# Deeper weight staging, with the pad rows and the list-table constants moved into reused SBUF

A Trainium2 kernel in raw Bass, reviewed for correctness before it was run.

## The reference

~~~python
import numpy as np
import jax
import jax.numpy as jnp
def _softmax(x, axis=-1):
    return jax.nn.softmax(x, axis=axis)
def _gelu(x):
    return jax.nn.gelu(x, approximate=True)
def _silu(x):
    return jax.nn.silu(x)
def _sigmoid(x):
    return jax.nn.sigmoid(x)
def _layernorm(x, axis=-1, eps=1e-05):
    m = jnp.mean(x, axis=axis, keepdims=True)
    v = jnp.var(x, axis=axis, keepdims=True)
    return (x - m) / jnp.sqrt(v + eps)
def _scatter_add(tgt, idx, src, axis=0):
    return tgt.at[idx].add(src)
def _segment_sum(src, seg, n):
    return jax.ops.segment_sum(src, seg, n)
kernel_name = 'mk_pixart_resid_d1_seqx_r4_7c2d63'
def setup_inputs(seed: int=0):
    np.random.seed(seed)
    _w = jnp.asarray
    def _rec_inputs():
        import jax
        import jax.numpy as jnp
        _rk = jax.random.key(seed)
        x = -0.0002928 + 1 * jax.random.normal(jax.random.fold_in(_rk, 1), (2, 1024, 256), jnp.float32)
        _lenS = 1024 - jax.random.randint(jax.random.fold_in(_rk, 7), (2,), 0, max(1, 1024 // 4) + 1, jnp.int32)
        _lenS2 = 77 - jax.random.randint(jax.random.fold_in(_rk, 8), (2,), 0, max(1, 77 // 4) + 1, jnp.int32)
        _ctx_1024P = jax.random.normal(jax.random.fold_in(_rk, 11), (2, 16, 256), jnp.float32)
        _ctx_1024c = jax.random.dirichlet(jax.random.fold_in(_rk, 511), 0.3 * jnp.ones((16,), jnp.float32), (2, 77))
        _ctx_1024t = jnp.einsum('bsk,bkd->bsd', _ctx_1024c, _ctx_1024P)
        _ctx_1024t = _ctx_1024t * jax.lax.rsqrt(jnp.mean(jnp.square(_ctx_1024t)) + 1e-12) * 0.953939
        ctx_1024 = -1.39393e-06 + 0.999914 * (_ctx_1024t + 0.3 * jax.random.normal(jax.random.fold_in(_rk, 611), (2, 77, 256), jnp.float32))
        condB_tau = jax.random.uniform(jax.random.fold_in(_rk, 12), (2,), jnp.float32, 0.0, 1.23395)
        fside_BxS2_0 = -0.00205293 + 0.99739 * jax.random.normal(jax.random.fold_in(_rk, 13), (2, 77), jnp.float32)
        return (x, ctx_1024, condB_tau, fside_BxS2_0)
    x, ctx_1024, condB_tau, fside_BxS2_0 = _rec_inputs()
    def _L0_xcond_setup():
        import jax, jax.numpy as jnp
        import numpy as np
        B, S, D, H = (2, 512, 256, 16)
        DK = D // H
        def _split_heads(x):
            b, s, _ = x.shape
            return x.reshape(b, s, H, DK).transpose(0, 2, 1, 3)
        key = jax.random.key(seed)
        ks = jax.random.split(key, 14)
        inp = {'query': jax.random.normal(ks[0], (B, S, D), jnp.float32), 'key': jax.random.normal(ks[1], (B, S, D), jnp.float32), 'value': jax.random.normal(ks[2], (B, S, D), jnp.float32), 'tau': jax.random.uniform(ks[3], (B, 1), jnp.float32, 0.5, 1.5), 'delta': jax.random.normal(ks[4], (B, S), jnp.float32)}
        sc = 1.0 / np.sqrt(D)
        for i, name in enumerate(['q', 'k', 'v', 'o']):
            inp[f'W{name}'] = jax.random.normal(ks[5 + 2 * i], (D, D), jnp.float32) * sc
            inp[f'b{name}'] = jax.random.normal(ks[6 + 2 * i], (D,), jnp.float32) * 0.01
        return inp
    _L0_xcond_all = _L0_xcond_setup()
    _L0_xcond_in = {k: v for k, v in _L0_xcond_all.items() if k in ('Wq', 'bq', 'Wk', 'bk', 'Wv', 'bv', 'Wo', 'bo')}
    del _L0_xcond_all
    def _L0_ffn_setup():
        import jax, jax.numpy as jnp
        import numpy as np
        E = 8
        K = 2
        D = 256
        key = jax.random.key(seed)
        k0, k1, k2, k3 = jax.random.split(key, 4)
        x = jax.random.normal(k0, (2, 512, D), dtype=jnp.float32)
        gate_w = jax.random.normal(k1, (D, E), dtype=jnp.float32) * 0.02
        fc_w = jax.random.normal(k2, (E, D, 4 * D), dtype=jnp.float32) * 0.02
        proj_w = jax.random.normal(k3, (E, 4 * D, D), dtype=jnp.float32) * 0.02
        return {'x': x, 'gate_w': gate_w, 'fc_w': fc_w, 'proj_w': proj_w}
    _L0_ffn_all = _L0_ffn_setup()
    _L0_ffn_in = {k: v for k, v in _L0_ffn_all.items() if k in ('gate_w', 'fc_w', 'proj_w')}
    del _L0_ffn_all
    return {'x': x, 'ctx_1024': ctx_1024, 'condB_tau': condB_tau, 'fside_BxS2_0': fside_BxS2_0, 'L0_xcond_Wq': _L0_xcond_in['Wq'], 'L0_xcond_bq': _L0_xcond_in['bq'], 'L0_xcond_Wk': _L0_xcond_in['Wk'], 'L0_xcond_bk': _L0_xcond_in['bk'], 'L0_xcond_Wv': _L0_xcond_in['Wv'], 'L0_xcond_bv': _L0_xcond_in['bv'], 'L0_xcond_Wo': _L0_xcond_in['Wo'], 'L0_xcond_bo': _L0_xcond_in['bo'], 'L0_ffn_gate_w': _L0_ffn_in['gate_w'], 'L0_ffn_fc_w': _L0_ffn_in['fc_w'], 'L0_ffn_proj_w': _L0_ffn_in['proj_w']}
def reference(x, ctx_1024, condB_tau, fside_BxS2_0, L0_xcond_Wq, L0_xcond_bq, L0_xcond_Wk, L0_xcond_bk, L0_xcond_Wv, L0_xcond_bv, L0_xcond_Wo, L0_xcond_bo, L0_ffn_gate_w, L0_ffn_fc_w, L0_ffn_proj_w):
    import jax
    import jax.numpy as jnp
    def _L0_xcond_ref(query, key, value, tau, delta, Wq, bq, Wk, bk, Wv, bv, Wo, bo):
        import jax, jax.numpy as jnp
        import numpy as np
        B, S, D, H = (2, 512, 256, 16)
        DK = D // H
        def _split_heads(x):
            b, s, _ = x.shape
            return x.reshape(b, s, H, DK).transpose(0, 2, 1, 3)
        q = _split_heads(query @ Wq.T + bq)
        k = _split_heads(key @ Wk.T + bk)
        v = _split_heads(value @ Wv.T + bv)
        scores = jnp.einsum('bhqd,bhkd->bhqk', q, k)
        scores = scores * tau[:, :, None, None] + delta[:, None, None, :]
        scores = scores / jnp.sqrt(jnp.asarray(DK, scores.dtype))
        p_attn = jax.nn.softmax(scores, axis=-1)
        x = jnp.einsum('bhqk,bhkd->bhqd', p_attn, v)
        x = x.transpose(0, 2, 1, 3).reshape(query.shape[0], -1, H * DK)
        return x @ Wo.T + bo
    def _L0_ffn_ref(x, gate_w, fc_w, proj_w):
        import jax, jax.numpy as jnp
        import numpy as np
        E = 8
        K = 2
        D = 256
        orig_shape = x.shape
        d = orig_shape[-1]
        xt = x.reshape(-1, d)
        gates = jax.nn.softmax(xt @ gate_w, axis=-1)
        top_v, top_i = jax.lax.top_k(gates, K)
        top_v = top_v / jnp.sum(top_v, axis=-1, keepdims=True)
        h = jnp.einsum('nd,edf->enf', xt, fc_w)
        h = jax.nn.gelu(h, approximate=False)
        eo = jnp.einsum('enf,efd->end', h, proj_w)
        eo_nt = jnp.swapaxes(eo, 0, 1)
        sel = jnp.take_along_axis(eo_nt, top_i[:, :, None], axis=1)
        out = jnp.sum(sel * top_v[:, :, None], axis=1)
        return out.reshape(orig_shape)
    x = x + _L0_xcond_ref(_layernorm(x, axis=-1), ctx_1024, ctx_1024, condB_tau[:, None], fside_BxS2_0, L0_xcond_Wq, L0_xcond_bq, L0_xcond_Wk, L0_xcond_bk, L0_xcond_Wv, L0_xcond_bv, L0_xcond_Wo, L0_xcond_bo)
    x = x + _L0_ffn_ref(_layernorm(x, axis=-1), L0_ffn_gate_w, L0_ffn_fc_w, L0_ffn_proj_w)
    return x
_drawn_inputs = setup_inputs
def setup_inputs(seed=0):
    import zlib
    import numpy as np
    out = dict(_drawn_inputs(seed))
    spreads = {}
    factors = {'fside_BxS2_0': 2.922,
     'L0_xcond_bq': 51.714,
     'L0_xcond_bk': 64.0,
     'L0_xcond_bv': 5.152,
     'L0_xcond_bo': 6.132}
    for name, (base, spread) in spreads.items():
        noise = np.random.default_rng([zlib.crc32(name.encode()), seed]).standard_normal(out[name].shape)
        drawn = base * np.exp(spread * noise) if base else spread * noise
        out[name] = jnp.asarray(drawn.astype(out[name].dtype))
    for name, factor in factors.items():
        out[name] = (out[name] * factor).astype(out[name].dtype)
    return out
~~~

## The kernel before

This version passed the check below.

Parts that the change does not touch are left out, as marked.

~~~python
from contextlib import ExitStack
import concourse.bass as bass
from concourse import mybir
F32 = mybir.dt.float32
F16 = mybir.dt.float16
BF16 = mybir.dt.bfloat16
I32 = mybir.dt.int32
U32 = mybir.dt.uint32
ALU = mybir.AluOpType
ACT = mybir.ActivationFunctionType
AX = mybir.AxisListType
P = 128
LN_EPS = 1e-5
W_SCALE = 64.0
H = 16
LIST_TILE = 256
LIST_PAD = LIST_TILE
class Chain:
    def __init__(self, eng, sem, base=0):
        self.eng, self.sem, self.base, self.n = eng, sem, base, 0
    def __call__(self, ins):
        self.n += 1
        ins.then_inc(self.sem, 1)
        self.eng.wait_ge(self.sem, self.base + self.n)
def settle(eng, passed):
    eng.sem_inc(passed, 1)
def wait(eng, sem, value):
    if not isinstance(value, int) or value > 0:
        eng.wait_ge(sem, value)
def build(nc, x, ctx_in, tau, fside, Wq, bq, Wk, bk, Wv, bv, Wo, bo, gate_w, fc_w, proj_w, out):
    B, S, D = x.shape
    KV = ctx_in.shape[1]
    E, _, F = fc_w.shape
    DK = D // H
    N = B * S
    T = 4
    BLK = T * P
    NBLK = N // BLK
    HALVES = S // BLK
    KD = D // P
    NG = H // 4
    U = NG * T
    CAP = N + LIST_PAD
    NT = (2 * N + E * (LIST_TILE - 1)) // LIST_TILE
    DUMMY = E * CAP
    ROW = D + 2
    SUB = LIST_TILE // P
    NP = F // (2 * P)
    WE = 2 * KD * F
    MAXT = N // LIST_TILE
    CH = 512
    assert (KD, DK, SUB, F // P, NBLK) == (2, 16, 2, 8, B * HALVES) and 2 * E * 4 * CH == NBLK * U * CH
    assert E * KD * F * 2 == NBLK * U * CH
    lists = nc.dram_tensor("lists", (E * CAP + LIST_TILE, ROW), F32, kind="Internal").ap()
    with ExitStack() as es:
        def sb(name, shape, dt=F32):
            return es.enter_context(nc.sbuf_tensor(name, shape, dt))
        def sem(name):
            return es.enter_context(nc.semaphore(name))
        ps = es.enter_context(nc.psum_tensor("ps", [P, 8, 512], F32))
        SCORE, PROBT, OUTB, SUMB, ODD = [0, 1], [4, 5], 6, 7, [2, 3]
        HID, YB, XB = [0, 1, 2, 3], [4, 5], [6, 7]
        ident = sb("ident", [P, P])
        tri = sb("tri", [P, P], BF16)
        ones_bf = sb("ones_bf", [P, P], BF16)
        head_mask = sb("head_mask", [P, 2, 4])
        iota_e = sb("iota_e", [P, E])
        pad_rows = sb("pad_rows", [P, SUB, ROW])
        fcw = sb("fcw", [P, E * WE], F16)
        prw = sb("prw", [P, E * WE], F16)
        gate = sb("gate", [P, KD, E])
        wqT = sb("wqT", [P, KD, D])
        woT = sb("woT", [P, KD, D])
        bq_sb = sb("bq_sb", [P, KD])
        bk_sb = sb("bk_sb", [P, KD])
        bo_sb = sb("bo_sb", [P, D])
        tau4 = sb("tau4", [P, B])
        w_stage = sb("w_stage", [P, 2, CH])
        kT = sb("kT", [P, KD, B, KV])
        v = sb("v", [KV, B, D])
        kbd = sb("kbd", [P, KD, 2, 4, KV])
        vpad = sb("vpad", [KV, H, 2 * DK])
        ones_pad = sb("ones_pad", [KV, 2, 2 * DK])
        dparts = sb("dparts", [3, B, KV], BF16)
        tau_cur = sb("tau_cur", [P, 1])
        bq_cur = sb("bq_cur", [P, KD])
        x_in = sb("x_in", [P, T, D])
        x1 = sb("x1", [P, T, D])
        xnT = sb("xnT", [P, 2, KD, BLK])
        qT = sb("qT", [P, KD, BLK])
# ... lines 91 to 93 left out
        arena = sb("arena", [P, 4096])
        rows = sb("rows", [P, T, 2, ROW])
        stats = sb("stats", [P, T, 6])
        mv = sb("mv", [P, T, 2])
# ... lines 98 to 100 left out
        which = sb("which", [P, 2, T])
        chosen = sb("chosen", [P, 2, T, E])
        chosen_bf = sb("chosen_bf", [P, T, E], BF16)
        place_t = sb("place_t", [P, T, E])
        place = sb("place", [P, E])
        list_base = sb("list_base", [1, E])
        pos = sb("pos", [P, 2, T], I32)
        tw = sb("tw", [P, 4, T])
        row_no = sb("row_no", [P, T])
        tab_j = sb("tab_j", [1, E, MAXT])
        tab_t = sb("tab_t", [1, NT, E])
        tile_row = sb("tile_row", [1, NT], I32)
        tile_w = sb("tile_w", [1, NT], I32)
        pad_at = sb("pad_at", [1, E], I32)
        y_row = sb("y_row", [P, 2, SUB], I32)
        y_scale = sb("y_scale", [P, 2, SUB])
        w_nat = arena[:, 0:2048].rearrange("p (w m d) -> p w m d", w=4, m=KD)
        wkvT = arena[:, 2048:3072].rearrange("p (w k d) -> p w k d", w=2, k=KD)
        ctx_nat = arena[0:KV, 3072:3584].rearrange("p (b d) -> p b d", b=B)
        ctxT = arena[:, 3584:3584 + KD * B * KV].rearrange("p (k n) -> p k n", k=KD)
        bv_sb = attnT[0:KV, 0, 0:D]
        d_row = attnT[0:1, 1, 0:B * KV]
        d_rest = qT[0:1, :, 0:B * KV]
        d_bf = qT[0:1, 0, 256:512].bitcast(BF16)
        d_bf3 = xnT[0:1, 0, 0, 0:256].bitcast(BF16)[:, 0:3 * B * KV]
        probsT = arena[0:KV, :].rearrange("p (s j n) -> p s j n", s=2, j=4)
        h16 = arena[:, 0:2048].bitcast(F16).rearrange("p (s c n) -> p s c n", s=4, c=2)
        h32 = arena[:, 2048:3072].rearrange("p (s n) -> p s n", s=2)
        xT16 = arena[:, 3072:4096].bitcast(F16).rearrange("p (s c n) -> p s c n", s=2, c=2)
        x_list = rows[:, 0:2, :, :]
        tab_w = xnT[0:1, 0, :, :].rearrange("p k n -> p (k n)")[:, 0:3 * NT * E].rearrange("p (w t e) -> p w t e", w=3, e=E)
        tab_r = qT[0:1, 0, 0:2 * NT].rearrange("p (r t) -> p r t", r=2)
        tab_s = qT[0:1, 0, 64:64 + 6 * E].rearrange("p (s e) -> p s e", e=E)
        tab_jw = qT[0:1, 0, 128:128 + E * MAXT].rearrange("p (e j) -> p e j", e=E)
        y = x_in[:, :, :].rearrange("p (s h) d -> p s h d", s=2)
        ctx_loaded, w_loaded, b_loaded, f_loaded = sem("ctx_loaded"), sem("w_loaded"), sem("b_loaded"), sem("f_loaded")
        x_loaded = sem("x_loaded")
        stage_loaded = [sem("stage_loaded0"), sem("stage_loaded1")]
        out_stored = sem("out_stored")
        consts_ready = sem("consts_ready")
        setup_pe, setup_act, setup_dve = sem("setup_pe"), sem("setup_act"), sem("setup_dve")
        d_split, d_moved = sem("d_split"), sem("d_moved")
        keys_ready, values_ready, x_bias_added = sem("keys_ready"), sem("values_ready"), sem("x_bias_added")
        pool_chain, dve_setup, dve_tab = sem("pool_chain"), sem("dve_setup"), sem("dve_tab")
        dve_chain = [sem(f"dve_chain{i}") for i in range(3)]
        hid_high, pool_passed, dve_passed, sp_passed = sem("hid_high"), sem("pool_passed"), sem("dve_passed"), sem("sp_passed")
        xn_ready, tau_ready, res_loaded = sem("xn_ready"), sem("tau_ready"), sem("res_loaded")
        xT_made, xT_copied, q_made, q_ready = sem("xT_made"), sem("xT_copied"), sem("q_made"), sem("q_ready")
        scores_made, shifted, probs_ready = sem("scores_made"), sem("shifted"), sem("probs_ready")
        pT_made, pT_copied, pv_made, attn_ready = sem("pT_made"), sem("pT_copied"), sem("pv_made"), sem("attn_ready")
        o_made, x1_ready = sem("o_made"), sem("x1_ready")
        rows_ready, rows_copied, logits_made = sem("rows_ready"), sem("rows_copied"), sem("logits_made")
        gap_ready, exp_ready, chosen_ready, ranks_made = sem("gap_ready"), sem("exp_ready"), sem("chosen_ready"), sem("ranks_made")
        pos_ready, scattered, rows_free = sem("pos_ready"), sem("scattered"), sem("rows_free")
        w_high, w_rest = sem("w_high"), sem("w_rest")
        tables_ready, pads_written = sem("tables_ready"), sem("pads_written")
        list_loaded = [sem("list_loaded0"), sem("list_loaded1")]
        lx_made, lx_high, lx_rest = sem("lx_made"), sem("lx_high"), sem("lx_rest")
        hid_made, gelu_ready, hid_split, y_made, y_ready = (
            sem("hid_made"), sem("gelu_ready"), sem("hid_split"), sem("y_made"), sem("y_ready"))
        y_added, taken, adds_before = sem("y_added"), sem("taken"), sem("adds_before")
        def chunks_at(u):
            first = u - 3 + sum(d < u for d in (4, 8, 12))
            return [] if u < 3 else [first, first + 1] if u in (4, 8, 12) else [first]
        def stage_dram(e, g, t):
            if g % 2 == 0:
                k, half = divmod(t, 2)
                return fc_w[bass.ds(e, 1), k * P:(k + 1) * P, half * CH:(half + 1) * CH].rearrange("e p n -> p (e n)")
            return proj_w[bass.ds(e, 1), 2 * t * P:(2 * t + 2) * P, :].rearrange("e (h p) n -> p (e h) n", p=P)
        def stage_sb(u, g):
            s = w_stage[:, u % 2, :]
            return s if g % 2 == 0 else s.rearrange("p (h n) -> p h n", h=2)
        def split_dst(e, g, t, part):
            if g % 2 == 0:
                k, half = divmod(t, 2)
                return fcw[:, bass.ds(e * WE + (2 * k + part) * F + half * CH, CH)]
            w = prw[:, :].rearrange("p (f c n) -> p f c n", c=2, n=D)
            return w[:, bass.ds(e * (F // P) + 2 * t, 2), part, :]
        block = es.enter_context(nc.Block())
        @block.sync
        def _(sp):
# ... lines 182 to 184 left out
            sp.dma_start(d_row, fside.rearrange("(a b) k -> a (b k)", a=1)).then_inc(f_loaded, 16)
            sp.dma_start(bk_sb[:], bk.rearrange("(m p) -> p m", p=P), allow_slow_non_contiguous=True).then_inc(b_loaded, 16)
            sp.dma_start(bq_sb[:], bq.rearrange("(m p) -> p m", p=P), allow_slow_non_contiguous=True).then_inc(b_loaded, 16)
            sp.dma_start(bv_sb, bv.rearrange("(a d) -> a d", a=1).to_broadcast([KV, D])).then_inc(b_loaded, 16)
            sp.dma_start(bo_sb[:], bo.rearrange("(a d) -> a d", a=1).to_broadcast([P, D])).then_inc(b_loaded, 16)
            sp.dma_start(tau4[:], tau.rearrange("(a b) -> a b", a=1).to_broadcast([P, B])).then_inc(b_loaded, 16)
            sp.dma_start(gate[:], gate_w.rearrange("(k p) e -> p k e", p=P)).then_inc(b_loaded, 16)
            x_blk0 = x.rearrange("b s d -> (b s) d")[0:BLK, :].rearrange("(t p) d -> p t d", p=P)
            sp.dma_start(x_in[:], x_blk0).then_inc(x_loaded, 16)
            sp.wait_ge(consts_ready, 1)
            sp.dma_start(out[N:N + LIST_PAD, :].rearrange("(h p) d -> p h d", p=P), pad_rows[:, :, 0:D]).then_inc(out_stored, 16)
            sp.dma_start(lists[DUMMY:DUMMY + LIST_TILE, :].rearrange("(h p) r -> p h r", p=P), pad_rows[:]).then_inc(pads_written, 16)
            x_rows = x.rearrange("b s d -> (b s) d")
            def load_block(dst, k, loaded):
                sp.dma_start(dst[:], x_rows[bass.ds(k * BLK, BLK), :].rearrange("(t p) d -> p t d", p=P)).then_inc(loaded, 16)
            def store_x1(k):
                sp.wait_ge(x1_ready, k + 1)
                sp.dma_start(out[bass.ds(k * BLK, BLK), :].rearrange("(t p) d -> p t d", p=P), x1[:]).then_inc(out_stored, 16)
            def body(k, post=True, pre=True):
                if pre:
                    sp.wait_ge(q_made, KD * k + 1)
                    load_block(x_in, k + 1, x_loaded)
                for c in range(U):
                    g, t = divmod(c, T)
                    wait(sp, w_rest, U * k + c - 1)
                    sp.dma_start(stage_sb(c, g), stage_dram(2 * k + g // 2, g, t)).then_inc(stage_loaded[c % 2], 16)
                    if post and c == 0:
                        sp.wait_ge(q_made, KD * (k + 1))
                        settle(sp, sp_passed)
                        sp.wait_ge(out_stored, 16 * k)
                        load_block(x1, k - 1, res_loaded)
                    if post and c == 8:
                        store_x1(k - 1)
            body(0, post=False)
            with sp.Fori(1, NBLK - 1) as k:
                body(k)
            body(NBLK - 1, pre=False)
            sp.wait_ge(rows_ready, NBLK - 1)
            sp.wait_ge(out_stored, 16 * NBLK)
            load_block(x1, NBLK - 1, res_loaded)
            store_x1(NBLK - 1)
            sp.wait_ge(tables_ready, 1)
            for e in range(E):
                at = sp.value_load(pad_at[0:1, e:e + 1], min_val=e * CAP, max_val=e * CAP + N)
                sp.dma_start(lists[bass.ds(at, LIST_PAD), :].rearrange("(h p) r -> p h r", p=P), pad_rows[:]).then_inc(pads_written, 16)
            sp.wait_ge(pads_written, 16 * (E + 1))
            sp.wait_ge(scattered, 16 * 2 * T * NBLK)
            def load_tile(t, slot):
                at = sp.value_load(tile_row[0:1, bass.ds(t, 1)], min_val=0, max_val=DUMMY)
                sp.dma_start(x_list[:, slot], lists[bass.ds(at, LIST_TILE), :].rearrange("(h p) r -> p h r", p=P)).then_inc(list_loaded[slot], 16)
            load_tile(0, 0)
            load_tile(1, 1)
            with sp.Fori(0, (NT - 2) // 2) as i:
                for s in range(2):
                    sp.wait_ge(lx_made, 2 * i + s + 1)
                    sp.wait_ge(taken, 2 * i + s + 1)
                    load_tile(2 * i + s + 2, s)
            for t in range(2 + (NT - 2) // 2 * 2, NT):
                sp.wait_ge(lx_made, t - 1)
                sp.wait_ge(taken, t - 1)
                load_tile(t, t % 2)
            sp.wait_ge(out_stored, 16 * (NBLK + 1))
            sp.wait_ge(y_added, 16 * SUB * NT)
        @block.gpsimd
        def _(pool):
            link = Chain(pool, pool_chain)
            link(pool.memset(pad_rows[:], 0.0))
            link(pool.iota(pad_rows[:, :, D + 1:D + 2].bitcast(I32), pattern=[[P, SUB], [0, 1]], base=N, channel_multiplier=1))
            link(pool.memset(ident[:], 0.0))
            link(pool.affine_select(out=ident[:], in_=ident[:], compare_op=ALU.not_equal, fill=1.0, base=0,
                                    pattern=[[-1, P]], channel_multiplier=1))
            pool.sem_inc(consts_ready, 1)
            link(pool.memset(ones_bf[:], 1.0))
            link(pool.memset(tri[:], 1.0))
            link(pool.affine_select(out=tri[:], in_=tri[:], compare_op=ALU.is_gt, fill=0.0, base=0,
                                    pattern=[[1, P]], channel_multiplier=-1))
            link(pool.memset(head_mask[:], 1.0))
            link(pool.affine_select(out=head_mask[:], in_=head_mask[:], compare_op=ALU.is_ge, fill=0.0, base=0,
                                    pattern=[[-DK, 2], [-2 * DK, 4]], channel_multiplier=1))
            link(pool.affine_select(out=head_mask[:], in_=head_mask[:], compare_op=ALU.is_ge, fill=0.0, base=DK - 1,
                                    pattern=[[DK, 2], [2 * DK, 4]], channel_multiplier=-1))
            for dst, base_step in ((iota_e, 1), (place, CAP), (list_base, CAP)):
                link(pool.iota(dst[:], pattern=[[base_step, E]], base=0, channel_multiplier=0, allow_small_or_imprecise_dtypes=True))
            link(pool.iota(row_no[:], pattern=[[P, T]], base=0, channel_multiplier=1, allow_small_or_imprecise_dtypes=True))
            link(pool.iota(tab_j[:], pattern=[[0, E], [LIST_TILE, MAXT]], base=0, channel_multiplier=0, allow_small_or_imprecise_dtypes=True))
            link(pool.iota(tab_t[:], pattern=[[1, NT], [0, E]], base=0, channel_multiplier=0, allow_small_or_imprecise_dtypes=True))
            link(pool.memset(ones_pad[:], 0.0))
            link(pool.memset(vpad[:], 0.0))
            for par in range(2):
                link(pool.memset(ones_pad[:, par, par * DK:(par + 1) * DK], 1.0))
            pool.sem_inc(consts_ready, 1)
            def batch_keys(b, m):
                wait(pool, scores_made, U * HALVES * b - (0 if m or not b else U // 2))
                pool.tensor_tensor(kbd[:, m].rearrange("p a j k -> p (a j) k"),
                                   kT[:, m, b:b + 1, :].to_broadcast([P, 8, KV]),
                                   head_mask[:].rearrange("p a (j o) -> p (a j) o", o=1).to_broadcast([P, 8, KV]), ALU.mult).then_inc(keys_ready, 1)
            def batch_values(b):
                wait(pool, pv_made, NG * HALVES * b)
                for par in range(2):
                    last = pool.tensor_copy(vpad[:, par::2, par * DK:(par + 1) * DK],
                                            v[:, b, :].rearrange("p (h d) -> p h d", h=H)[:, par::2, :])
                last.then_inc(values_ready, 1)
            def weight_rest(k, c):
                g, t = divmod(c, T)
                pool.wait_ge(w_high, U * k + c + 1)
                pool.tensor_tensor(split_dst(2 * k + g // 2, g, t, 1), stage_sb(c, g), split_dst(2 * k + g // 2, g, t, 0), ALU.subtract).then_inc(w_rest, 1)
            def residual_bias(k):
                pool.wait_ge(res_loaded, 16 * (k + 1))
                pool.tensor_tensor(x1[:], x1[:], bo_sb[:].rearrange("p (o d) -> p o d", o=1).to_broadcast([P, T, D]), ALU.add).then_inc(x_bias_added, 1)
            def scatter(k):
                pool.wait_ge(rows_copied, k + 1)
# ... lines 296 to 301 left out
            def free_rows(k):
                pool.wait_ge(scattered, 16 * 2 * T * (k + 1))
                pool.sem_inc(rows_free, 1)
            pool.wait_ge(setup_act, 7)
            pool.wait_ge(setup_dve, 2)
            pool.sem_inc(rows_free, 1)
            for m in range(KD):
                batch_keys(0, m)
            batch_values(0)
            for k in range(NBLK):
                if k >= 2:
                    scatter(k - 2)
                if k and k % HALVES == 0:
                    batch_keys(k // HALVES, 1)
                    batch_values(k // HALVES)
                for c in range(U):
                    weight_rest(k, c)
                    if c == 2 and k >= 1:
                        residual_bias(k - 1)
                    if c == 4 and k >= 2:
                        free_rows(k - 2)
                    if c == 6 and (k + 1) % HALVES == 0 and k + 1 < NBLK:
                        batch_keys((k + 1) // HALVES, 0)
            scatter(NBLK - 2)
            residual_bias(NBLK - 1)
            free_rows(NBLK - 2)
            scatter(NBLK - 1)
            pool.wait_ge(out_stored, 16 * (NBLK + 1))
            def add_tile(t, s, first=False):
                if not first:
                    pool.wait_ge(y_added, 16 * SUB * t)
                pool.sem_inc(adds_before, 1)
                pool.wait_ge(y_ready, t + 1)
                settle(pool, pool_passed)
                for h in range(SUB):
                    pool.indirect_dma_start(out[:, :], bass.IndirectOffsetOnAxis(ap=y_row[:, s, h:h + 1], axis=0),
                                            y[:, s, h, :], None, compute_op=ALU.add).then_inc(y_added, 16)
            add_tile(0, 0, first=True)
            with pool.Fori(0, (NT - 1) // 2) as i:
                for s2 in range(2):
                    add_tile(2 * i + s2 + 1, (s2 + 1) % 2)
            pool.wait_ge(y_added, 16 * SUB * NT)
        @block.tensor
        def _(pe):
# ... lines 346 to 382 left out
            def scores(k, u):
                g, t = divmod(u, T)
                m, par = divmod(g, 2)
                if u % (U // 2) == 0:
                    pe.wait_ge(q_ready, KD * k + m + 1)
                    pe.wait_ge(keys_ready, KD * (k // HALVES) + m + 1)
                wait(pe, shifted, U * k + u - 1)
                o = ps[:, SCORE[u % 2], 0:4 * KV]
                pe.matmul(o, qT[:, m, t * P:(t + 1) * P], kbd[:, m, par].rearrange("p j k -> p (j k)"), start=True, stop=False)
                pe.matmul(o, ones_bf[0:3, :], dparts[:, bass.ds(k // HALVES, 1), :].to_broadcast([3, 4, KV]), start=False, stop=True).then_inc(scores_made, 1)
            def transpose_probs(k, u):
                pe.wait_ge(probs_ready, U * k + u + 1)
                wait(pe, pT_copied, U * k + u - 1)
                for j in range(4):
                    last = pe.transpose(ps[0:KV, PROBT[u % 2], j * P:(j + 1) * P], probs[:, u % 4, j, :], ident[:])
                last.then_inc(pT_made, 1)
            def weigh_values(k, g, parts=(0, 1)):
                m, par = divmod(g, 2)
                if 0 in parts:
                    pe.wait_ge(pT_copied, U * k + T * (g + 1))
                    if g == 0:
                        pe.wait_ge(values_ready, k // HALVES + 1)
                    if par == 0:
                        wait(pe, attn_ready, T * (KD * k + m))
                for part in parts:
                    for j in range(4):
# ... lines 409 to 429 left out
            def ranks(k):
                pe.wait_ge(chosen_ready, k + 1)
                pe.matmul(ps[:, ODD[0], 0:T * E], tri[:], chosen_bf[:].rearrange("p t e -> p (t e)"), start=True, stop=False, skip_group_check=True)
                for t in range(T - 1):
                    later = T - 1 - t
                    pe.matmul(ps[:, ODD[0], (t + 1) * E:T * E].rearrange("p (t e) -> p t e", e=E), ones_bf[:],
                              chosen_bf[:, t:t + 1, :].to_broadcast([P, later, E]), start=False, stop=(t == T - 2), skip_group_check=True)
                for t in range(T):
                    last = pe.matmul(ps[:, ODD[0], T * E:(T + 1) * E], ones_bf[:], chosen_bf[:, t, :], start=(t == 0), stop=(t == T - 1),
                                     skip_group_check=True)
                last.then_inc(ranks_made, 1)
            def body(k, post=True, pre=True):
                n_first, n_second = (2 * k + 1 if post else 2), (2 * k + 2 if pre else 2 * k + 1)
                if not post:
# ... lines 444 to 502 left out
            pe.wait_ge(tables_ready, 1)
            pe.wait_ge(w_high, NBLK * U)
            pe.wait_ge(w_rest, NBLK * U)
            def list_rows(t, s, n):
                pe.wait_ge(list_loaded[s], 16 * n)
                for k in range(KD):
                    for h in range(SUB):
                        last = pe.transpose(ps[:, XB[s], (k * SUB + h) * P:(k * SUB + h + 1) * P], x_list[:, s, h, k * P:(k + 1) * P], ident[:])
                last.then_inc(lx_made, 1)
            def hidden(t, s, step, w):
                if step == 0:
                    pe.wait_ge(lx_rest, t + 1)
                for f2 in range(2):
                    f = 2 * step + f2
                    o = ps[:, HID[step], f2 * LIST_TILE:(f2 + 1) * LIST_TILE]
                    n = 0
                    for k in range(KD):
                        for wp, xp in ((0, 0), (0, 1), (1, 0)):
                            last = pe.matmul(o, fcw[:, bass.ds(w + ((2 * k + wp) * F + f * P), P)],
                                             xT16[:, s, xp, k * LIST_TILE:(k + 1) * LIST_TILE], start=(n == 0), stop=(n == 3 * KD - 1))
                            n += 1
                last.then_inc(hid_made, 1)
            def outputs(t, s, step, w):
                pe.wait_ge(hid_split, NP * t + step + 1)
                for f2 in range(2):
                    for wp, hp in ((0, 0), (0, 1), (1, 0)):
                        for h in range(SUB):
                            first = (step, f2, wp, hp, h) == (0, 0, 0, 0, 0)
                            final = (step, f2, wp) == (NP - 1, 1, 1)
                            last = pe.matmul(ps[:, YB[s], h * D:(h + 1) * D],
                                             h16[:, step, hp, f2 * LIST_TILE + h * P:f2 * LIST_TILE + (h + 1) * P],
                                             prw[:, bass.ds(w + (2 * (2 * step + f2) + wp) * D, D)],
                                             start=first, stop=final, skip_group_check=True)
                if step == NP - 1:
                    last.then_inc(y_made, 1)
            def weights_of(t):
                return pe.value_load(tile_w[0:1, bass.ds(t, 1)], min_val=0, max_val=(E - 1) * WE)
            LAG = 2
            def tile(t, s, w_last, more=True):
                w = weights_of(t)
                for step in range(NP):
# ... lines 544 to 551 left out
            tile(0, 0, None)
            with pe.Fori(0, (NT - 3) // 2) as i:
                for s2 in range(2):
                    tile(2 * i + (s2 + 1), 1 - s2, weights_of(2 * i + s2))
            for t in range(NT - 2, NT):
                tile(t, t % 2, weights_of(t - 1), more=t < NT - 1)
            w = weights_of(NT - 1)
            for step in range(NP - LAG, NP):
                outputs(NT - 1, (NT - 1) % 2, step, w)
        @block.scalar
        def _(act):
# ... lines 563 to 568 left out
            for m in range(KD):
                act.wait_ge(setup_pe, 6 + m)
                act.activation(kT[:, m].rearrange("p b k -> p (b k)"), ps[:, 5 + m, 0:B * KV], ACT.Identity, bias=bk_sb[:, m:m + 1]).then_inc(setup_act, 1)
            for i in range(3):
                act.wait_ge(d_split, 1)
# ... lines 574 to 578 left out
            def copy_queries(k, m):
                if m == 0:
                    act.wait_ge(tau_ready, k + 1)
                act.wait_ge(q_made, KD * k + m + 1)
                act.activation(qT[:, m, :], ps[:, ODD[m], :], ACT.Identity, bias=bq_cur[:, m:m + 1], scale=tau_cur[:, 0:1]).then_inc(q_ready, 1)
            def exponentials(k, u):
                act.wait_ge(shifted, U * k + u + 1)
                act.activation(probs[:, u % 4], probs[:, u % 4], ACT.Exp).then_inc(probs_ready, 1)
            def copy_probs(k, u):
                act.wait_ge(pT_made, U * k + u + 1)
                g, t = divmod(u, T)
                if t == 0:
                    wait(act, pv_made, NG * k + g - 1)
                act.copy(probsT[:, g % 2, :, t * P:(t + 1) * P], ps[0:KV, PROBT[u % 2], :].rearrange("p (j n) -> p j n", j=4)).then_inc(pT_copied, 1)
            def weight_high(k, c):
                g, t = divmod(c, T)
                act.wait_ge(stage_loaded[c % 2], 16 * (U // 2 * k + c // 2 + 1))
                act.activation(split_dst(2 * k + g // 2, g, t, 0), stage_sb(c, g), ACT.Copy, scale=W_SCALE)
                act.activation(w_stage[:, c % 2, :], w_stage[:, c % 2, :], ACT.Copy, scale=W_SCALE).then_inc(w_high, 1)
            def both_rows(k):
                act.wait_ge(rows_ready, k + 1)
                act.copy(rows[:, :, 1, 0:D], rows[:, :, 0, 0:D]).then_inc(rows_copied, 1)
            def gap_exponential(k):
                act.wait_ge(gap_ready, k + 1)
                act.activation(tw[:, 1, :], tw[:, 0, :], ACT.Exp).then_inc(exp_ready, 1)
            def body(k, post=True, pre=True):
                n_first, n_second = (2 * k + 1 if post else 2), (2 * k + 2 if pre else 2 * k + 1)
                for u in range(U):
# ... lines 607 to 641 left out
            def gelu(t, step, first=False):
                act.wait_ge(hid_made, NP * t + step + 1)
                if not (first and step < 2):
                    act.wait_ge(hid_split, NP * t + step - 1)
                act.activation(h32[:, step % 2, :], ps[:, HID[step], :], ACT.Gelu, scale=1.0 / W_SCALE).then_inc(gelu_ready, 1)
            def tile(t, s, first=False, more=True):
                for step in range(NP):
                    gelu(t, step, first)
                    if step == 1 and more:
                        row_high(t + 1, 1 - s)
            row_high(0, 0)
            tile(0, 0, first=True)
            with act.Fori(0, (NT - 3) // 2) as i:
                for s2 in range(2):
                    tile(2 * i + (s2 + 1), 1 - s2)
            for t in range(NT - 2, NT):
                tile(t, t % 2, more=t < NT - 1)
        @block.vector
        def _(dve):
# ... lines 661 to 673 left out
            DVE_CHAIN = 66
            def rows_norm(src, dst):
# ... lines 676 to 684 left out
                def rstd():
                    var, half_bits, r, a, b = (ln[:, i, :] for i in range(5))
                    link(dve.tensor_scalar(var, mv[:, :, 1], LN_EPS, None, ALU.add))
                    link(dve.tensor_scalar(half_bits.bitcast(I32), var.bitcast(I32), 1, None, ALU.logical_shift_right))
                    link(dve.tensor_scalar(r.bitcast(I32), half_bits.bitcast(I32), -1.0, float(0x5F3759DF), ALU.mult, ALU.add))
                    for _ in range(3):
                        link(dve.scalar_tensor_tensor(out=a, in0=var, scalar=-0.5, in1=r, op0=ALU.mult, op1=ALU.mult))
                        link(dve.tensor_tensor(b, a, r, ALU.mult))
                        link(dve.scalar_tensor_tensor(out=r, in0=b, scalar=1.5, in1=r, op0=ALU.add, op1=ALU.mult))
                def scale(ready):
                    for t in range(T):
                        last = dve.tensor_scalar(dst(t), src[:, t, :], mv[:, t, 0:1], ln[:, 2, t:t + 1], ALU.subtract, ALU.mult)
                    last.then_inc(ready, 1)
                return statistics, rstd, scale
            statistics1, rstd1, scale1 = rows_norm(x_in, lambda t: x_in[:, t, :])
            statistics2, rstd2, scale2 = rows_norm(x1, lambda t: rows[:, t, 0, 0:D])
            def tau_of(k):
                wait(dve, q_ready, KD * k)
                link(dve.tensor_scalar(tau_cur[:], tau4[:, bass.ds(k // HALVES, 1)], 0.25, None, ALU.mult))
                dve.tensor_scalar(bq_cur[:], bq_sb[:], tau_cur[:, 0:1], None, ALU.mult).then_inc(tau_ready, 1)
            def shifted_scores(k, u):
                s = ps[:, SCORE[u % 2], 0:4 * KV].rearrange("p (j k) -> p j k", j=4)
                dve.wait_ge(scores_made, U * k + u + 1)
                link(dve.tensor_reduce(nmax[:, u % 2, :], s, AX.X, ALU.max, negate=True))
                wait(dve, pT_made, U * k + u - 3)
                dve.tensor_tensor(probs[:, u % 4], s, nmax[:, u % 2, :].rearrange("p (j o) -> p j o", o=1).to_broadcast([P, 4, KV]), ALU.add).then_inc(shifted, 1)
            def divide(k, m, t):
# ... lines 712 to 715 left out
            def residual(k, i):
# ... lines 717 to 719 left out
                ts = range(2 * i, 2 * i + 2)
                link(dve.tensor_tensor(x1[:, 2 * i:2 * i + 2, :], ps[:, ODD[i], :].rearrange("p (t d) -> p t d", t=2), x1[:, 2 * i:2 * i + 2, :], ALU.add))
                if i == 1:
                    dve.sem_inc(x1_ready, 1)
                    settle(dve, dve_passed)
                statistics2(ts)
# ... lines 726 to 743 left out
            def row_notes(k):
# ... lines 745 to 749 left out
                for s in range(2):
                    last = dve.tensor_copy(rows[:, :, s, D + 1].bitcast(I32), row_no[:])
                link(last)
                dve.tensor_scalar(row_no[:], row_no[:], float(BLK), None, ALU.add)
# ... lines 754 to 765 left out
            def scale_rows(k):
                dve.wait_ge(rows_free, k + 1)
                scale2(rows_ready)
            def body(k, post=True, pre=True):
                after = {u: [] for u in range(U)}
                if pre:
# ... lines 772 to 817 left out
            link(dve.tensor_tensor(length, place[0:1, :], list_base[:], ALU.subtract))
            link(dve.tensor_tensor(tab_jw[:], length.rearrange("p (e o) -> p e o", o=1).to_broadcast([1, E, MAXT]), tab_j[:], ALU.is_gt))
            link(dve.tensor_reduce(tiles, tab_jw[:], AX.X, ALU.add))
            link(dve.tensor_tensor_scan(end, one, tiles, 0.0, ALU.mult, ALU.add))
# ... lines 822 to 839 left out
            def take_weights(t, s, n, first=False):
# ... lines 841 to 843 left out
                dve.tensor_copy(y_row[:, s, :], x_list[:, s, :, D + 1].bitcast(I32))
                dve.tensor_scalar(y_scale[:, s, :], x_list[:, s, :, D], 1.0 / W_SCALE, None, ALU.mult).then_inc(taken, 1)
            def split_hidden(t, step):
                dve.wait_ge(gelu_ready, NP * t + step + 1)
# ... lines 848 to 850 left out
            def results(t, s):
# ... lines 852 to 854 left out
                last.then_inc(y_ready, 1)
            def tile(t, s, first=False, more=True):
                for step in range(NP):
                    split_hidden(t, step)
# ... lines 859 to 872 left out
_INS = ['x', 'ctx_1024', 'condB_tau', 'fside_BxS2_0', 'L0_xcond_Wq', 'L0_xcond_bq', 'L0_xcond_Wk', 'L0_xcond_bk',
        'L0_xcond_Wv', 'L0_xcond_bv', 'L0_xcond_Wo', 'L0_xcond_bo', 'L0_ffn_gate_w', 'L0_ffn_fc_w', 'L0_ffn_proj_w']
def kernel(**inputs):
# ... lines 876 to 881 left out
    for name in _INS:
        a = _np.ascontiguousarray(inputs[name])
        arrays[f"in_{name}"] = a
        args.append(nc.dram_tensor(f"in_{name}", a.shape, _mybir.dt.from_np(a.dtype), kind="ExternalInput").ap())
    b, s, d = arrays["in_x"].shape
    args.append(nc.dram_tensor("out", (b * s + LIST_PAD, d), F32, kind="ExternalOutput").ap())
# ... lines 888 to 891 left out
~~~

## The change

The change deepens expert-weight staging from two buffers to four, so that weight loads can run further ahead of the ScalarE and GpSimd split. To pay for the space, the pad rows move into `x1`: they are built once for the early pad stores and rebuilt after the last block is stored. The table constants `tab_j` and `tab_t` move into partition 0 of `kT`, written once the last batch's keys have been taken from it. New waits and a `pads_made` semaphore hand the shared memory over.

~~~diff
--- before.py
+++ after.py
@@ -47,8 +47,9 @@
     SUB = LIST_TILE // P
     NP = F // (2 * P)
     WE = 2 * KD * F
     MAXT = N // LIST_TILE
+    STAGES = 4
     CH = 512
     assert (KD, DK, SUB, F // P, NBLK) == (2, 16, 2, 8, B * HALVES) and 2 * E * 4 * CH == NBLK * U * CH
     assert E * KD * F * 2 == NBLK * U * CH
     lists = nc.dram_tensor("lists", (E * CAP + LIST_TILE, ROW), F32, kind="Internal").ap()
@@ -64,9 +65,8 @@
         tri = sb("tri", [P, P], BF16)
         ones_bf = sb("ones_bf", [P, P], BF16)
         head_mask = sb("head_mask", [P, 2, 4])
         iota_e = sb("iota_e", [P, E])
-        pad_rows = sb("pad_rows", [P, SUB, ROW])
         fcw = sb("fcw", [P, E * WE], F16)
         prw = sb("prw", [P, E * WE], F16)
         gate = sb("gate", [P, KD, E])
         wqT = sb("wqT", [P, KD, D])
@@ -74,9 +74,9 @@
         bq_sb = sb("bq_sb", [P, KD])
         bk_sb = sb("bk_sb", [P, KD])
         bo_sb = sb("bo_sb", [P, D])
         tau4 = sb("tau4", [P, B])
-        w_stage = sb("w_stage", [P, 2, CH])
+        w_stage = sb("w_stage", [P, STAGES, CH])
         kT = sb("kT", [P, KD, B, KV])
         v = sb("v", [KV, B, D])
         kbd = sb("kbd", [P, KD, 2, 4, KV])
         vpad = sb("vpad", [KV, H, 2 * DK])
@@ -106,10 +106,8 @@
         list_base = sb("list_base", [1, E])
         pos = sb("pos", [P, 2, T], I32)
         tw = sb("tw", [P, 4, T])
         row_no = sb("row_no", [P, T])
-        tab_j = sb("tab_j", [1, E, MAXT])
-        tab_t = sb("tab_t", [1, NT, E])
         tile_row = sb("tile_row", [1, NT], I32)
         tile_w = sb("tile_w", [1, NT], I32)
         pad_at = sb("pad_at", [1, E], I32)
         y_row = sb("y_row", [P, 2, SUB], I32)
@@ -127,16 +125,20 @@
         h16 = arena[:, 0:2048].bitcast(F16).rearrange("p (s c n) -> p s c n", s=4, c=2)
         h32 = arena[:, 2048:3072].rearrange("p (s n) -> p s n", s=2)
         xT16 = arena[:, 3072:4096].bitcast(F16).rearrange("p (s c n) -> p s c n", s=2, c=2)
         x_list = rows[:, 0:2, :, :]
+        pad_rows = x1[:, :, :].rearrange("p t d -> p (t d)")[:, 0:SUB * ROW].rearrange("p (h r) -> p h r", h=SUB)
+        tab_c = kT[0:1, :, :, :].rearrange("p m b k -> p (m b k)")
+        tab_t = tab_c[:, 0:NT * E].rearrange("p (t e) -> p t e", e=E)
+        tab_j = tab_c[:, NT * E:(NT + MAXT) * E].rearrange("p (e j) -> p e j", e=E)
         tab_w = xnT[0:1, 0, :, :].rearrange("p k n -> p (k n)")[:, 0:3 * NT * E].rearrange("p (w t e) -> p w t e", w=3, e=E)
         tab_r = qT[0:1, 0, 0:2 * NT].rearrange("p (r t) -> p r t", r=2)
         tab_s = qT[0:1, 0, 64:64 + 6 * E].rearrange("p (s e) -> p s e", e=E)
         tab_jw = qT[0:1, 0, 128:128 + E * MAXT].rearrange("p (e j) -> p e j", e=E)
         y = x_in[:, :, :].rearrange("p (s h) d -> p s h d", s=2)
         ctx_loaded, w_loaded, b_loaded, f_loaded = sem("ctx_loaded"), sem("w_loaded"), sem("b_loaded"), sem("f_loaded")
         x_loaded = sem("x_loaded")
-        stage_loaded = [sem("stage_loaded0"), sem("stage_loaded1")]
+        stage_loaded = [sem(f"stage_loaded{i}") for i in range(STAGES)]
         out_stored = sem("out_stored")
         consts_ready = sem("consts_ready")
         setup_pe, setup_act, setup_dve = sem("setup_pe"), sem("setup_act"), sem("setup_dve")
         d_split, d_moved = sem("d_split"), sem("d_moved")
@@ -153,8 +155,9 @@
         gap_ready, exp_ready, chosen_ready, ranks_made = sem("gap_ready"), sem("exp_ready"), sem("chosen_ready"), sem("ranks_made")
         pos_ready, scattered, rows_free = sem("pos_ready"), sem("scattered"), sem("rows_free")
         w_high, w_rest = sem("w_high"), sem("w_rest")
         tables_ready, pads_written = sem("tables_ready"), sem("pads_written")
+        pads_made = sem("pads_made")
         list_loaded = [sem("list_loaded0"), sem("list_loaded1")]
         lx_made, lx_high, lx_rest = sem("lx_made"), sem("lx_high"), sem("lx_rest")
         hid_made, gelu_ready, hid_split, y_made, y_ready = (
             sem("hid_made"), sem("gelu_ready"), sem("hid_split"), sem("y_made"), sem("y_ready"))
@@ -167,9 +170,9 @@
                 k, half = divmod(t, 2)
                 return fc_w[bass.ds(e, 1), k * P:(k + 1) * P, half * CH:(half + 1) * CH].rearrange("e p n -> p (e n)")
             return proj_w[bass.ds(e, 1), 2 * t * P:(2 * t + 2) * P, :].rearrange("e (h p) n -> p (e h) n", p=P)
         def stage_sb(u, g):
-            s = w_stage[:, u % 2, :]
+            s = w_stage[:, u % STAGES, :]
             return s if g % 2 == 0 else s.rearrange("p (h n) -> p h n", h=2)
         def split_dst(e, g, t, part):
             if g % 2 == 0:
                 k, half = divmod(t, 2)
@@ -193,8 +196,9 @@
             sp.dma_start(x_in[:], x_blk0).then_inc(x_loaded, 16)
             sp.wait_ge(consts_ready, 1)
             sp.dma_start(out[N:N + LIST_PAD, :].rearrange("(h p) d -> p h d", p=P), pad_rows[:, :, 0:D]).then_inc(out_stored, 16)
             sp.dma_start(lists[DUMMY:DUMMY + LIST_TILE, :].rearrange("(h p) r -> p h r", p=P), pad_rows[:]).then_inc(pads_written, 16)
+            sp.wait_ge(pads_written, 16)
             x_rows = x.rearrange("b s d -> (b s) d")
             def load_block(dst, k, loaded):
                 sp.dma_start(dst[:], x_rows[bass.ds(k * BLK, BLK), :].rearrange("(t p) d -> p t d", p=P)).then_inc(loaded, 16)
             def store_x1(k):
@@ -205,10 +209,10 @@
                     sp.wait_ge(q_made, KD * k + 1)
                     load_block(x_in, k + 1, x_loaded)
                 for c in range(U):
                     g, t = divmod(c, T)
-                    wait(sp, w_rest, U * k + c - 1)
-                    sp.dma_start(stage_sb(c, g), stage_dram(2 * k + g // 2, g, t)).then_inc(stage_loaded[c % 2], 16)
+                    wait(sp, w_rest, U * k + c + 1 - STAGES)
+                    sp.dma_start(stage_sb(c, g), stage_dram(2 * k + g // 2, g, t)).then_inc(stage_loaded[c % STAGES], 16)
                     if post and c == 0:
                         sp.wait_ge(q_made, KD * (k + 1))
                         settle(sp, sp_passed)
                         sp.wait_ge(out_stored, 16 * k)
@@ -223,8 +227,9 @@
             sp.wait_ge(out_stored, 16 * NBLK)
             load_block(x1, NBLK - 1, res_loaded)
             store_x1(NBLK - 1)
             sp.wait_ge(tables_ready, 1)
+            sp.wait_ge(pads_made, 1)
             for e in range(E):
                 at = sp.value_load(pad_at[0:1, e:e + 1], min_val=e * CAP, max_val=e * CAP + N)
                 sp.dma_start(lists[bass.ds(at, LIST_PAD), :].rearrange("(h p) r -> p h r", p=P), pad_rows[:]).then_inc(pads_written, 16)
             sp.wait_ge(pads_written, 16 * (E + 1))
@@ -247,10 +252,12 @@
             sp.wait_ge(y_added, 16 * SUB * NT)
         @block.gpsimd
         def _(pool):
             link = Chain(pool, pool_chain)
-            link(pool.memset(pad_rows[:], 0.0))
-            link(pool.iota(pad_rows[:, :, D + 1:D + 2].bitcast(I32), pattern=[[P, SUB], [0, 1]], base=N, channel_multiplier=1))
+            def make_pads():
+                link(pool.memset(pad_rows[:], 0.0))
+                link(pool.iota(pad_rows[:, :, D + 1:D + 2].bitcast(I32), pattern=[[P, SUB], [0, 1]], base=N, channel_multiplier=1))
+            make_pads()
             link(pool.memset(ident[:], 0.0))
             link(pool.affine_select(out=ident[:], in_=ident[:], compare_op=ALU.not_equal, fill=1.0, base=0,
                                     pattern=[[-1, P]], channel_multiplier=1))
             pool.sem_inc(consts_ready, 1)
@@ -265,10 +272,8 @@
                                     pattern=[[DK, 2], [2 * DK, 4]], channel_multiplier=-1))
             for dst, base_step in ((iota_e, 1), (place, CAP), (list_base, CAP)):
                 link(pool.iota(dst[:], pattern=[[base_step, E]], base=0, channel_multiplier=0, allow_small_or_imprecise_dtypes=True))
             link(pool.iota(row_no[:], pattern=[[P, T]], base=0, channel_multiplier=1, allow_small_or_imprecise_dtypes=True))
-            link(pool.iota(tab_j[:], pattern=[[0, E], [LIST_TILE, MAXT]], base=0, channel_multiplier=0, allow_small_or_imprecise_dtypes=True))
-            link(pool.iota(tab_t[:], pattern=[[1, NT], [0, E]], base=0, channel_multiplier=0, allow_small_or_imprecise_dtypes=True))
             link(pool.memset(ones_pad[:], 0.0))
             link(pool.memset(vpad[:], 0.0))
             for par in range(2):
                 link(pool.memset(ones_pad[:, par, par * DK:(par + 1) * DK], 1.0))
@@ -313,8 +318,11 @@
                     scatter(k - 2)
                 if k and k % HALVES == 0:
                     batch_keys(k // HALVES, 1)
                     batch_values(k // HALVES)
+                    if k // HALVES == B - 1:
+                        link(pool.iota(tab_j[:], pattern=[[0, E], [LIST_TILE, MAXT]], base=0, channel_multiplier=0, allow_small_or_imprecise_dtypes=True))
+                        link(pool.iota(tab_t[:], pattern=[[1, NT], [0, E]], base=0, channel_multiplier=0, allow_small_or_imprecise_dtypes=True))
                 for c in range(U):
                     weight_rest(k, c)
                     if c == 2 and k >= 1:
                         residual_bias(k - 1)
@@ -324,10 +332,12 @@
                         batch_keys((k + 1) // HALVES, 0)
             scatter(NBLK - 2)
             residual_bias(NBLK - 1)
             free_rows(NBLK - 2)
+            pool.wait_ge(out_stored, 16 * (NBLK + 1))
+            make_pads()
+            pool.sem_inc(pads_made, 1)
             scatter(NBLK - 1)
-            pool.wait_ge(out_stored, 16 * (NBLK + 1))
             def add_tile(t, s, first=False):
                 if not first:
                     pool.wait_ge(y_added, 16 * SUB * t)
                 pool.sem_inc(adds_before, 1)
@@ -591,11 +601,11 @@
                     wait(act, pv_made, NG * k + g - 1)
                 act.copy(probsT[:, g % 2, :, t * P:(t + 1) * P], ps[0:KV, PROBT[u % 2], :].rearrange("p (j n) -> p j n", j=4)).then_inc(pT_copied, 1)
             def weight_high(k, c):
                 g, t = divmod(c, T)
-                act.wait_ge(stage_loaded[c % 2], 16 * (U // 2 * k + c // 2 + 1))
+                act.wait_ge(stage_loaded[c % STAGES], 16 * (U // STAGES * k + c // STAGES + 1))
                 act.activation(split_dst(2 * k + g // 2, g, t, 0), stage_sb(c, g), ACT.Copy, scale=W_SCALE)
-                act.activation(w_stage[:, c % 2, :], w_stage[:, c % 2, :], ACT.Copy, scale=W_SCALE).then_inc(w_high, 1)
+                act.activation(w_stage[:, c % STAGES, :], w_stage[:, c % STAGES, :], ACT.Copy, scale=W_SCALE).then_inc(w_high, 1)
             def both_rows(k):
                 act.wait_ge(rows_ready, k + 1)
                 act.copy(rows[:, :, 1, 0:D], rows[:, :, 0, 0:D]).then_inc(rows_copied, 1)
             def gap_exponential(k):
~~~

## The check

The check is the build for the chip, then a run in the instruction-level simulator with its race detector on. The run must end, and the outputs must be finite and agree with the reference within bounds. The ways it can end:

A. it passes
B. a data race: two accesses to the same memory (SBUF, PSUM or DRAM) that nothing orders, a PSUM bank conflict among them
C. a semaphore race: a wait that different increments can meet, or an increment or clear that is not ordered with a wait and can change what the wait sees
D. deadlock or hang: instructions wait on each other for ever, whether the build finds the cycle, the simulator stops, or the run times out
E. NaN or inf turns up in an output or on the way
F. wrong values: finite, but they differ from the reference by more than the check allows
G. a read of memory that was never written or still holds another tile's data, or an access out of bounds
H. the build refuses the kernel: no space, an operand or instruction that the hardware rules do not allow, or a check of the builder such as low-precision accumulation
I. the chip stops the program with an error

## The review, before the run

Sizes: B=2, S=1024, N=2048, BLK=512, NBLK=4, HALVES=2, U=16, E=8, NT=23, MAXT=8, SUB*ROW=516.

**Staging ring.** Load n = U*k+c refills the slot of load n-4, so it needs n-3 finished splits. `wait(sp, w_rest, U * k + c + 1 - STAGES)` asks exactly that. Each slot gets four loads per block, which matches `16 * (U // STAGES * k + c // STAGES + 1)`. At most one DMA per `stage_loaded` semaphore is in flight. Safe.

**Space.** w_stage grows by 4096 bytes per partition. The removed tensors return 2064+256+736 = 3056 bytes, a net growth of 1040. Summing the visible tensors and guessing the hidden ones gives about 212,000 bytes, against about 208 KiB (212,992) usable. It is tight but appears to fit.

**Tables in `kT`.** 184+64 = 248 elements fit in the row of 308. `tab_j` (184..247) overlaps the last `batch_keys(1, 1)` read (231..307), but that read is earlier on the same engine and in the same partition. `batch_keys(1, 0)` ran in trip k=1. The iotas are linked, and DVE later waits `rows_free >= 4`, which pool raises after them. Safe.

**First pads in `x1`.** Pool writes them before `consts_ready`. Two DMAs read them. The one into `lists` is closed by the new `sp.wait_ge(pads_written, 16)`. The one into `out` is closed by `sp.wait_ge(out_stored, 16 * k)` at k=1, before the first `load_block(x1, ...)`. At that point the pad store is the only increment of `out_stored`. Safe.

**Second pads in `x1`.** This place deserves the least trust. The sequence on pool is `free_rows(NBLK - 2)`, `pool.wait_ge(out_stored, 16 * (NBLK + 1))`, `make_pads()`, `scatter(NBLK - 1)`.

- The count of 80 is the pad store plus four `store_x1`. It proves that the last store DMA has read `x1`.
- That store waits only for `x1_ready >= 4`. DVE raises it in `residual` straight after the residual add, before `statistics2(ts)` and before `scale_rows(3)`.
- `scale2` comes from `rows_norm(x1, ...)` and reads `src[:, t, :]` for all four t. `make_pads` writes flat elements 0..515: all of t=0 and t=1, and four elements of t=2.
- `scale_rows(3)` waits `rows_free >= 4`. The four increments are the initial one and `free_rows(0)`, `(1)` and `(2)`. The last of these comes just before the `out_stored` wait, so this edge runs from pool to DVE and does not hold the memset back.
- The opposite edge would be `rows_ready >= 4`, or `rows_copied >= 4` inside `scatter(NBLK - 1)`. That scatter stands after `make_pads()`.

After `x1_ready`, DVE (statistics, about a dozen linked rstd operations, four scales) and the SP store followed by the pool memset are two unordered branches. Both touch `x1`. The old code guarded the same hazard one block earlier with `sp.wait_ge(rows_ready, NBLK - 1)` before it reloaded `x1`. The rebuild has no counterpart. If the memset won, the last block's rows would also be normalised from zeros.

**Progress.** `out_stored` at 80 does not depend on `scatter(3)`. SP waits `pads_made` only after its last store. No cycle is visible.

**Other orders.** The rebuilt pads reach SP through `pads_made` after linked writes. The final `pads_written` wait is still 16*(E+1). The looser `w_rest` wait might have carried an edge for the `x1` reload inside the loop, but `q_made` and `out_stored` waits stand there as well.

**Numerics.** The arithmetic is unchanged.

Chances: A 11%, B 77%, C 2%, D 2%, E 1%, F 3%, G 1%, H 3%, I 0%.

Forecast: B

## The result

The version failed with a data race.

~~~text
RaceCondition: Single-core race (core 0)
WRITE(kT) without proper synchronization with prior op READ(kT) which is Pool instruction #70, but this WRITE is only synchronized with Pool instructions through #57.
Prior Instruction I-653 :  PL TensorTensor wait:S[scores_made]>=32 out=[dt.float32@kbd_set+616:[[1232, 128], [1, 616]]] in=[dt.float32@kT_set+231:[[308, 128], [0, 8], [1, 77]], dt.float32@head_mask_set:[[8, 128], [1, 8], [0, 77]]] op=AluOpType.mult  update:S[keys_ready]++1
Current Instruction I-657 :  PL Iota out=[dt.float32@kT_set+184:[[308, 1], [1, 64]]] pattern=[[0, 8], [256, 8]] base=0 channel_multiplier=0  update:S[pool_chain]++1
~~~

## The repair

A later version passed the same check. Against the failing version:

~~~diff
--- before.py
+++ after.py
@@ -314,31 +314,33 @@
                 batch_keys(0, m)
             batch_values(0)
             for k in range(NBLK):
                 if k >= 2:
                     scatter(k - 2)
                 if k and k % HALVES == 0:
                     batch_keys(k // HALVES, 1)
                     batch_values(k // HALVES)
                     if k // HALVES == B - 1:
+                        pool.wait_ge(keys_ready, KD * B)
                         link(pool.iota(tab_j[:], pattern=[[0, E], [LIST_TILE, MAXT]], base=0, channel_multiplier=0, allow_small_or_imprecise_dtypes=True))
                         link(pool.iota(tab_t[:], pattern=[[1, NT], [0, E]], base=0, channel_multiplier=0, allow_small_or_imprecise_dtypes=True))
                 for c in range(U):
                     weight_rest(k, c)
                     if c == 2 and k >= 1:
                         residual_bias(k - 1)
                     if c == 4 and k >= 2:
                         free_rows(k - 2)
                     if c == 6 and (k + 1) % HALVES == 0 and k + 1 < NBLK:
                         batch_keys((k + 1) // HALVES, 0)
             scatter(NBLK - 2)
             residual_bias(NBLK - 1)
             free_rows(NBLK - 2)
+            pool.wait_ge(rows_ready, NBLK)
             pool.wait_ge(out_stored, 16 * (NBLK + 1))
             make_pads()
             pool.sem_inc(pads_made, 1)
             scatter(NBLK - 1)
             def add_tile(t, s, first=False):
                 if not first:
                     pool.wait_ge(y_added, 16 * SUB * t)
                 pool.sem_inc(adds_before, 1)
                 pool.wait_ge(y_ready, t + 1)
~~~

## Which parts matter

Each of these was run through the same check:

- only the part of the repair at lines 323 to 323 (from `link(pool.iota(tab_j[:], pattern=[[0, E], [LIST_TILE, MAXT]], base=0, `) of the failing version: failed with a data race ("RaceCondition: Single-core race (core 0) / WRITE(x1) without proper synchronization with prior op READ(x1) which is DVE instruction #468, but this WRITE is only synchronized with DVE instructions through #467. / Prior Instruction I-5307 : DVE BNStats out=[dt.float32@stats_set+12:[[24, 128], [1, 6]]] in=[dt.float32@x1_set+512:[[1024, 128], [1, 256]]] ")
- only the part of the repair at lines 336 to 336 (from `pool.wait_ge(out_stored, 16 * (NBLK + 1))`) of the failing version: failed with a data race, as before

## Why

The change gave two buffers a second use, and each lacked one ordering edge. The simulator stopped at the first. The part runs show that the second is real too.

**First fault, `kT`.** `tab_j` and `tab_t` used to be separate tensors, filled during set-up. Now they are views of partition 0 of `kT`. With NT=23, E=8 and MAXT=8, `tab_t` covers elements 0..183 and `tab_j` covers 184..247.

In trip k=2 the GpSimd queue runs `batch_keys(k // HALVES, 1)`, that is `batch_keys(1, 1)`. It reads `kT[:, 1, 1, :]`, which starts at 154+77 = 231 and runs to 307. The tool prints this as `kT_set+231`, with `S[scores_made]>=32`, which is U * HALVES * 1.

Next comes `batch_values(1)`, and then the `tab_j` iota, printed as `kT_set+184` with 64 elements. On partition 0, elements 231..247 are both read and rewritten.

The read signals its completion on `keys_ready`. GpSimd does not wait on that semaphore before the iota. `link(...)` waits on `pool_chain` after its own instruction, so it orders what follows the iota and not what came before. The detector does not accept program order as ordering here: the read is Pool instruction #70, and the write is "only synchronized with Pool instructions through #57".

**Second fault, `x1`.** `make_pads()` rewrites flat elements 0..515 of `x1` after `pool.wait_ge(out_stored, 16 * (NBLK + 1))`. That count proves that the last store has read `x1`. The store waits only for `x1_ready`, and DVE raises `x1_ready` in `residual` before `statistics2(ts)`. For i=1 the statistics start at t=2, which is element 512. The run of the first part alone names that read: `in=[dt.float32@x1_set+512:[[1024, 128], [1, 256]]]`. It shares elements 512..515 with the pads. The later `scale2` reads of all four t are equally unordered against the rebuild.

**The repair.** `pool.wait_ge(keys_ready, KD * B)` asks for 4, which is every `batch_keys` call (two m, two batches), so both reads of batch 1 have finished. With only this line, the report moves from `kT` to `x1`.

`pool.wait_ge(rows_ready, NBLK)` asks for the fourth `rows_ready`, raised on the last scale of the last block. All DVE reads of `x1` come before that. With only this line, the check fails with a data race as before.

Both lines are therefore needed, each for its own fault, and the repair has no idle line. Each waits for the completion of the reads in conflict, so they order the accesses and do not hide them.

The second wait stands in the right place. `scale_rows(3)` needs `rows_free` at 4, and the fourth increment comes from `free_rows(NBLK - 2)`, just above. Placed before that call, it would block for ever (not run).

**Not settled.** The reports do not say whether the `tab_t` iota would also have raced with a `kT` read. The printed part of the `x1` report does not show whether the memset or the iota in `make_pads()` was the writer. The memset comes first.

## On a chip

The `x1` race could do harm: the Trainium skill's page "Trainium Architecture — The Big Picture" says engines run independently with only semaphores between them, so a pad rebuild that overtook the DVE reads would feed zeros into the last block's normalisation. The `kT` race is probably only the checker's objection. The Trainium skill's page "GPSIMD Engine Reference" says a core starts the next instruction once its own share of the previous one is done, and partition 0 belongs to one core for both accesses; no run on a chip is shown.

## The review in hindsight

The letter was right, but the fault the tool reported first was looked at and closed as safe. The step was: "`tab_j` (184..247) overlaps the last `batch_keys(1, 1)` read (231..307), but that read is earlier on the same engine and in the same partition." The overlap was counted exactly. What went unchecked was whether program order on one engine counts as ordering for the detector.

The kernel's own code argues against that. `class Chain` makes an engine wait for the completion of each instruction passed to it. The `batch_keys` instruction is not linked, and its completion goes to `keys_ready`, which the GpSimd code shown never waits on. Asking which wait brings `keys_ready` back to GpSimd before the iota would have shown the gap.

The place the review trusted least, the pad rebuild in `x1`, was a real second fault. Its reasoning holds: `x1_ready` precedes `statistics2(ts)`, the rebuild reaches "four elements of t=2", and the `rows_copied` wait stands after `make_pads()`. The part run reports a read at exactly that spot, and the repair adds the missing `rows_ready` wait. The space did fit, as the review judged, since the build succeeded.

## What to carry to other kernels

When a tensor is turned into a view of memory that already has a use, list every earlier reader of the overlapping bytes and find a wait on each one's completion before the new write. Readers on the writer's own queue belong on that list: this detector rejected a GpSimd write behind an unwaited GpSimd read. A semaphore that proves one reader finished, such as a store, does not by itself prove that another reader of the same buffer has finished. The race report here named only the first fault, so check every other reuse in the same change before calling it repaired.
